# Two attention phases, each followed by top-two routing over eight experts

A Trainium2 kernel in raw Bass, and a series of changes to it. Each change is traced through the code, then its result is given.

The kernel queues instructions for five engines in `Queue` objects and orders them across queues only by the tokens that `go` returns and `wait` consumes. Each phase walks 8 batches of 512 rows in 64 units: `xpose` and `proj_qk` build split query and key parts, `scores`, `exps` and `scale` form the softmax, and `flip` and `attend` multiply by `V`. Generators in `jobs` interleave normalisation, loads and gating with this loop, while the dictionaries `bank_free`, `qk_used`, `t_q` and `t_xT` carry the tokens that guard PSUM banks and SBUF slots. `experts` then ranks tokens per expert, builds the slot list `idx` by 64 accumulated one-hot matmuls into `bank[2]`, and runs the expert layers on gathered rows.

## The inputs

The reference program's inputs, by name, type and shape:

~~~text
L0_attn_a_x: float32 [8, 512, 256]
L0_attn_a_w_qkv: float32 [256, 3072]
L0_attn_a_w_out: float32 [1024, 256]
L0_attn_a_b_out: float32 [256]
L0_attn_b_w_aq: float32 [256, 8, 128]
L0_attn_b_w_ak: float32 [256, 8, 128]
L0_attn_b_w_av: float32 [256, 8, 128]
L0_attn_b_w_ao: float32 [8, 128, 256]
L0_ffn_norm_w: float32 [256]
L0_ffn_gate_w: float32 [8, 256]
L0_ffn_gate_b: float32 [8]
L0_ffn_mlp1_w: float32 [8, 512, 256]
L0_ffn_mlp1_b: float32 [8, 512]
L0_ffn_mlp2_w: float32 [8, 256, 256]
L0_ffn_mlp2_b: float32 [8, 256]
~~~

## The kernel

This version passes the check below. Parts that the changes do not touch are left out, as marked.

~~~python
from contextlib import ExitStack
from math import log2
import numpy as np
import concourse.bass as bass
from concourse import mybir
F32 = mybir.dt.float32
F32R = mybir.dt.float32r
I32 = mybir.dt.int32
U32 = mybir.dt.uint32
ALU = mybir.AluOpType
ACT = mybir.ActivationFunctionType
AX = mybir.AxisListType.X
NB, N, D = 8, 512, 256
TT = N // 128
NT = NB * TT
E, HID = 8, 256
NS = 2 * NT + E - 1
NSP = 72
WIDE = 1280
OFF = [0, 128, 384, 768]
PTO = [0, 512, 1024, 896]
LIMIT, ALPHA = 7.0, 1.702
C_ID, C_IOTA, C_TRI, C_P, C_TOK, C_I8 = 0, 128, 256, 384, 385, 417
C_N = 432
class Sem:
    def __init__(self, h, step):
        self.h, self.step, self.n = h, step, 0
    def tick(self):
        self.n += self.step
        return (self, self.n)
class Queue:
    def __init__(self):
        self.items, self.waited = [], {}
    def wait(self, *tokens):
        for t in tokens:
            if t is None:
                continue
            if isinstance(t, list):
                self.wait(*t)
                continue
            s, v = t
            if self.waited.get(id(s), 0) < v:
                self.waited[id(s)] = v
                self.items.append(lambda e, s=s, v=v: e.wait_ge(s.h, v))
    def go(self, fn, *tokens, sig=None):
        self.wait(*tokens)
        if sig is None:
            self.items.append(fn)
            return None
        t = sig.tick()
        self.items.append(lambda e: fn(e).then_inc(sig.h, sig.step))
        return t
    def play(self, e):
        for f in self.items:
            f(e)
def program(nc, T):
    ctx = ExitStack()
    PE, AC, DV, PO, SP = Queue(), Queue(), Queue(), Queue(), Queue()
    sems = {}
    def S(name, step=1):
        if name not in sems:
            sems[name] = Sem(ctx.enter_context(nc.semaphore(name)), step)
        return sems[name]
    def dma(dst, src, name, *tokens):
        return SP.go(lambda e: e.dma_start(dst, src), *tokens, sig=S(name, 16))
    def dram(name, shape):
        return nc.dram_tensor(name, shape, F32).ap()
    with ctx:
        def sb(name, shape, dt=F32, c=ctx):
            return c.enter_context(nc.sbuf_tensor(name, shape, dt))
        bank = [ctx.enter_context(nc.psum_tensor(f"bank{i}", [128, 512], F32)) for i in range(8)]
# ... lines 72 to 91 left out
        WO = sb("WO", [128, 8, D])
# ... lines 93 to 102 left out
        t_cst = t_cst[-1]
        t_mh = DV.go(lambda e: e.memset(mhalf[:], -0.5), sig=S("v_mh"))
        for q in (PE, AC, DV, PO):
            q.wait(t_cst)
        PO.wait(t_mh)
        def bias_rows():
            braw = stage[:, 0, 0:48]
            t = dma(braw, T["mlp_b"], "d_b0")
            t_bh = AC.go(lambda e: e.copy(bh[:], braw), t, sig=S("a_bh"))
            t_bl = DV.go(lambda e: e.tensor_tensor(bl[:], braw, bh[:].bitcast(F32), ALU.subtract), t_bh, t, sig=S("v_bl"))
            dma(bD[0].rearrange("(p n) -> p n", p=128), bh[:].bitcast(F32), "d_b1", t_bh)
            dma(bD[1].rearrange("(p n) -> p n", p=128), bl[:].bitcast(F32), "d_b1", t_bl)
        wsplit, t_raw, wo_free, t_gw = {}, {}, {}, []
        def load_raw(ph, last_proj):
            return [[dma(raw1[:, 4 * i:4 * i + 4], T["w1"][:, 4 * i:4 * i + 4], f"d_raw{ph}{i}", last_proj)
                     for i in range(2)], dma(raw2, T["w2"].rearrange("p x k n -> p (x k n)"), f"d_raw{ph}2", last_proj)]
        def split_weights(ph, slots, free, extra):
            parts = [(c, kc) for c in (0, 2, 4, 1, 3, 5) for kc in range(2)]
            loaded, ns = [], len(slots)
            def load(n):
                c, kc = parts[n]
                loaded.append(dma(slots[n % ns], T["qkv"][ph][:, kc, c * 512:(c + 1) * 512], f"d_st{ph}_{n % ns}",
                                  free[n % ns], extra))
            for n in range(ns):
                load(n)
            yield
            for n, (c, kc) in enumerate(parts):
                k = n % ns
                cs = slice(c * 512, (c + 1) * 512)
                t = loaded[n]
                a = AC.go(lambda e, k=k, kc=kc, cs=cs: e.copy(Wh[:, kc, cs], slots[k]), t, extra, sig=S("a_whi"))
                b = DV.go(lambda e, k=k, kc=kc, cs=cs: e.tensor_tensor(
                    Wl[:, kc, cs], slots[k], Wh[:, kc, cs].bitcast(F32), ALU.subtract), a, t, extra, sig=S("v_wlo"))
                free[k] = [a, b]
                if n + ns < len(parts):
                    load(n + ns)
                wsplit[(ph, c)] = [a, b]
                yield
        def attention(ph, start, t_prev):
            A = ph == 0
            HU = 2 if A else 1
            KD = 64 if A else 128
            NU = NB * 8
            c = ExitStack()
            def b(name, shape, dt=F32):
                return sb(f"{name}_{ph}", shape, dt, c)
            with c:
                tab = b("tab", [128, 16, 512]) if A else b("tab", [128, 3, 512])
                NX = 2 if A else 3
                X = b("X", [128, NX, TT, D])
                xn = b("xn", [128, TT, D])
                xTh = b("xTh", [128, 2, 512], F32R)
                xTl = b("xTl", [128, 2, 512], F32R)
                Qh, Ql, Kh, Kl = (b(f"q{i}", [128, 2, 512], F32R) for i in range(4))
                V = b("V", [128, 2, TT, 512])
                NP = 3 if A else 2
                P = b("P", [128, NP, WIDE])
                PT = b("PT", [128, 2, WIDE])
                OT = b("OT", [128, 8, 512])
                mx = b("mx", [128, NP, 4])
# ... lines 163 to 165 left out
                sts = b("st", [128, 2, TT, 6])
                mvs = b("mv", [128, 2, TT, 2])
                ves = b("ve", [128, 2, TT])
                rstds = b("rstd", [128, 2, TT])
                xs = b("xs", [128, TT, D])
                hh = b("hh", [128, TT, D])
                hT = b("hT", [128, 2, 512])
                ss = b("ss", [128, TT])
                r2 = b("r2", [128, TT])
                lg = b("lg", [128, TT, E])
                v8 = b("v8", [128, TT, E])
                i8 = b("i8", [128, TT, E], U32)
                if8 = b("if8", [128, TT, E])
                dv = b("dv", [128, TT])
                if A:
                    xl = xn
                else:
                    xl = b("xl", [128, TT, D])
                    rp = b("rp", [128, 2, 2, 512])
                    rf = b("rf", [128, 2, 512])
                    yg = b("yg", [128, 4, 2, D])
                jobs = []
                k0 = dma(X[:, 0], T["x"][0].rearrange("(t p) d -> p t d", p=128), "d_x0") if A else None
                if A:
                    weights = split_weights(0, [OT[:, i] for i in range(8)], [None] * 8, None)
                    next(weights)
                    t_tab = [dma(tab[:, 4 * i:4 * i + 4], T["tab"][ph][:, 4 * i:4 * i + 4], f"d_tab{i}", start)
                             for i in range(4)]
                    dma(nw[:], T["norm_w"].partition_broadcast(128), "d_gw")
                    dma(gw[:], T["gate_wT"], "d_gw")
                    t_gw.append(dma(gb[:], T["gate_b"].partition_broadcast(128), "d_gw"))
                    wo_free[0] = dma(WO[:], T["wo"][0], "d_wo0")
                else:
# ... lines 199 to 209 left out
                B_Q, B_S, B_T, B_O, B_M = (0, 1), (2, 3), (4, 5), 6, 7
                cnt = {"s": 0, "t": 0}
                def tick(n=1):
                    while jobs and n:
                        n -= 1
                        if next(jobs[0], jobs) is jobs:
                            jobs.pop(0)
                def need(what, key):
                    while key not in what:
                        tick()
                def load_x(bt):
                    k = bt % NX
                    free = t_y.get(bt - NX)
                    if A and bt == 0:
                        t_x[bt] = k0
                        return
                    if A:
                        t_x[bt] = dma(X[:, k], T["x"][bt].rearrange("(t p) d -> p t d", p=128), f"d_x{k}", free)
                        return
                    prev = rD[0].rearrange("(b t p) d -> b p t d", p=128, t=TT)
                    tx = dma(X[:, k], prev[bt], f"d_x{k}", free)
                    for t in range(TT):
                        g = bt * TT + t
                        yield
                        a = DV.go(lambda e, k=k, t=t, g=g: e.scalar_tensor_tensor(
                            X[:, k, t], yg[:, t, 0], w1[:, g:g + 1], X[:, k, t], ALU.mult, ALU.add), tx, t_yg[g],
                            sig=S("v_cb"))
                        yg_free[t] = DV.go(lambda e, k=k, t=t, g=g: e.scalar_tensor_tensor(
                            X[:, k, t], yg[:, t, 1], w2[:, g:g + 1], X[:, k, t], ALU.mult, ALU.add), a, sig=S("v_cb"))
                    t_x[bt] = yg_free[TT - 1]
                t_yg, yg_free = {}, [None] * TT
                def gather_y(bt):
                    for t in range(TT):
                        g = bt * TT + t
                        for j in range(2):
                            t_yg[g] = PO.go(lambda e, t=t, j=j, g=g: e.indirect_dma_start(
                                yg[:, t, j, :], None, yD[0], bass.IndirectOffsetOnAxis(ap=dI[:, j, g:g + 1], axis=0)),
                                yg_free[t], t_prev, sig=S(f"d_yg{t}", 16))
                            yield
                def norm(w, src, dst, ready, free):
                    st, mv, ve, rstd = sts[:, w], mvs[:, w], ves[:, w], rstds[:, w]
                    ts = None
                    for t in range(TT):
                        ts = DV.go(lambda e, t=t: e.bn_stats(st[:, t], src(t)), ready, sig=S("v_st"))
                        if t % 2:
                            yield
                    for t in range(TT):
                        ta = DV.go(lambda e, t=t: e.bn_aggr(mv[:, t], st[:, t]), ts, sig=S("v_ag"))
                    tp = PO.go(lambda e: e.tensor_scalar(ve, mv[:, :, 1], 1e-5, None, ALU.add), ta, sig=S("p_ve"))
                    tp = PO.go(lambda e: e.tensor_tensor(rstd, ve, mhalf[:], ALU.pow), tp, sig=S("p_rs"))
                    for _ in range(5 if A else 4):
                        yield
                    for t in range(TT):
                        tn = DV.go(lambda e, t=t: e.tensor_scalar(dst[:, t], src(t), mv[:, t, 0:1], rstd[:, t:t + 1],
                                                                  ALU.subtract, ALU.mult), tp, free, sig=S("v_xn"))
                        if t % 2:
                            yield
                    return tn
                t_xn, xn_used, xl_used = {}, [None], [None]
                def pre(bt):
                    k = bt % NX
                    tn = yield from norm(0, lambda t: X[:, k, t], xn, t_x[bt], xn_used[0])
                    t_xpre[bt] = tn
                    if A:
                        for t in range(TT):
                            t_xpre[bt] = PO.go(lambda e, t=t: e.tensor_tensor(X[:, k, t], X[:, k, t], bout[:], ALU.add),
                                               tn, sig=S("p_xb"))
                    t_xn[bt] = tn
                def transpose4(src, kc, ready):
                    for t in range(TT):
                        tp = PE.go(lambda e, t=t: e.transpose(bank[B_M][:, t * 128:(t + 1) * 128],
                                                             src[:, t, kc * 128:(kc + 1) * 128], ident),
                                   ready, bank_free[B_M], sig=S("m_tr") if t == TT - 1 else None)
                    return tp
                def xpose(bt, kc):
                    need(t_xn, bt)
                    tp = transpose4(xn, kc, t_xn[bt])
                    if kc == 1:
                        xn_used[0] = tp
                    a = AC.go(lambda e: e.copy(xTh[:, kc], bank[B_M][:]), tp, xT_used[0], sig=S("a_xT"))
                    v = DV.go(lambda e: e.tensor_tensor(xTl[:, kc], bank[B_M][:], xTh[:, kc].bitcast(F32),
                                                        ALU.subtract), a, xT_used[0], sig=S("v_xT"))
                    bank_free[B_M] = [v]
                    t_xT[bt] = [a, v]
                def mm3(out, lh, ll, rh, rl, first, last, sig, *tok):
                    PE.go(lambda e: e.matmul(out, lh, rh, start=first, stop=False), *tok)
                    PE.go(lambda e: e.matmul(out, lh, rl, start=False, stop=False))
                    return PE.go(lambda e: e.matmul(out, ll, rh, start=False, stop=last), sig=sig if last else None)
                def proj_v(u, ts4):
# ... lines 299 to 302 left out
                    for t in ts4:
# ... lines 304 to 309 left out
                        if A:
                            a = DV.go(lambda e, t=t, bk=bk: e.tensor_copy(V[:, vk, t], bk[:]), tp, v_used.get(g - 2),
                                      sig=S("v_v"))
                        else:
                            a = AC.go(lambda e, t=t, bk=bk: e.copy(V[:, vk, t], bk[:]), tp, v_used.get(g - 2),
                                      sig=S("a_v"))
                        bank_free[B_Q[t % 2]] = [a]
                        t_v.setdefault(g, []).append(a)
                    xT_used[0] = tp
                def proj_qk(u, j, later=False):
                    bt, p = divmod(u, 8)
                    k = u % 2
                    H, L = ((Qh, Ql), (Kh, Kl))[j]
                    bk = bank[B_Q[j]]
                    c0 = j * 1024 + p * 128
                    for kc in range(2):
                        tp = mm3(bk[:], Wh[:, kc, c0:c0 + 128], Wl[:, kc, c0:c0 + 128], xTh[:, kc], xTl[:, kc],
                                 kc == 0, kc == 1, S("m_qk"), wsplit[(ph, 2 * j + p // 4)], t_xT[bt], bank_free[B_Q[j]])
                    xT_used[0] = tp
                    used = qk_used.get(u - 2)
                    t_q.setdefault(u, [])
                    if A:
                        a = AC.go(lambda e: e.copy(H[:, k], bk[:]), tp, used, sig=S("a_qk"))
                        def low():
                            v = DV.go(lambda e: e.tensor_tensor(L[:, k], bk[:], H[:, k].bitcast(F32), ALU.subtract), a,
                                      used, sig=S("v_qk"))
                            bank_free[B_Q[j]] = [v]
                            t_q[u].extend([a, v])
                        lows.append(low)
                        return
                    rj = rp[:, j]
                    def rope():
                        DV.go(lambda e: e.tensor_tensor(rj[:, 0], bk[:], tab[:, 1], ALU.mult), tp, rope_free[j],
                              sig=S("v_rp"))
                        DV.go(lambda e: e.tensor_tensor(rj[0:64, 1], bk[64:128, :], tab[64:128, 2], ALU.mult),
                              sig=S("v_rp"))
                        v = DV.go(lambda e: e.tensor_tensor(rj[64:128, 1], bk[0:64, :], tab[0:64, 2], ALU.mult),
                                  sig=S("v_rp"))
                        bank_free[B_Q[j]] = [v]
                        g = PO.go(lambda e: e.tensor_tensor(rf[:, j], rj[:, 0], rj[:, 1], ALU.add), v, rf_free[j],
                                  sig=S("p_rf"))
                        rope_free[j] = rope_done[j] = g
                    if j and later:
                        lows.append(rope)
                    else:
                        rope()
                def proj(u, early=lambda: None, later=False):
                    if u % 4 == 0:
                        early()
                        proj_v(u, range(TT))
                    proj_qk(u, 0)
                    tick()
                    if u % 4:
                        early()
                    proj_qk(u, 1, later)
                rope_done = [None, None]
                def rope_split(u):
                    k = u % 2
                    for j, (H, L) in enumerate(((Qh, Ql), (Kh, Kl))):
                        used = qk_used.get(u - 2)
                        a = AC.go(lambda e, H=H, j=j: e.copy(H[:, k], rf[:, j]), rope_done[j], used, sig=S("a_qk"))
                        l = PO.go(lambda e, H=H, L=L, j=j: e.tensor_tensor(
                            L[:, k], rf[:, j], H[:, k].bitcast(F32), ALU.subtract), a, used, sig=S("p_lo"))
                        rf_free[j] = [a, l]
                        t_q[u] += [a, l]
                rope_free, rf_free = [None, None], [None, None]
                def scores(h, between=()):
                    between = list(between)
                    u, hl = divmod(h, HU)
                    k = u % 2
                    r = slice(64 * hl, 64 * hl + 64) if A else slice(0, 128)
                    pb = h % NP
                    tb = tab[:, h % 16] if A else tab[:, 0]
                    for t in reversed(range(TT)):
                        s = B_S[cnt["s"] % 2]
                        cnt["s"] += 1
                        w = (t + 1) * 128
                        ts = slice(t * 128, w)
                        tp = mm3(bank[s][:, 0:w], Qh[r, k, ts], Ql[r, k, ts], Kh[r, k, 0:w], Kl[r, k, 0:w],
                                 True, True, S("m_s"), t_q[u], bank_free[s])
                        v = DV.go(lambda e, s=s, w=w, t=t: e.tensor_tensor_reduce(
                            out=P[:, pb, OFF[t]:OFF[t] + w], in0=bank[s][:, 0:w], in1=tb[:, 512 - w:512], scale=1.0,
                            scalar=-3e38, op0=ALU.add, op1=ALU.max, accum_out=mx[:, pb, t:t + 1]),
                            tp, t_tab[h % 16 // 4 if A else 0], p_used.get(h - NP), sig=S("v_mx"))
                        bank_free[s] = [v]
                        if lows and h > 1 and t == (1 if A else 3):
                            lows.pop(0)()
                        if between:
                            between.pop(0)()
                        tick()
                    qk_used[u] = tp
                    sc = 0.125 if A else 1.0 / 128
                    t_nm[h] = DV.go(lambda e: e.tensor_scalar(nm[:, pb], mx[:, pb], -sc, None, ALU.mult), v, sig=S("v_nm"))
                t_nm, lows = {}, []
                def exps(h):
                    pb = h % NP
                    sc = 0.125 if A else 1.0 / 128
                    for t in range(TT):
                        ps = P[:, pb, OFF[t]:OFF[t] + (t + 1) * 128]
                        a = AC.go(lambda e, ps=ps, t=t: e.activation(ps, ps, ACT.Exp, bias=nm[:, pb, t:t + 1], scale=sc,
                                                                     accum_out=rs[:, pb, t:t + 1]), t_nm[h], sig=S("a_exp"))
                    p_exp[h] = a
                def scale(h):
                    pb = h % NP
                    r = DV.go(lambda e: e.reciprocal(rc[:, pb], rs[:, pb]), p_exp[h], sig=S("v_rc"))
                    for t in range(TT):
                        ps = P[:, pb, OFF[t]:OFF[t] + (t + 1) * 128]
                        v = DV.go(lambda e, ps=ps, t=t: e.tensor_scalar(ps, ps, rc[:, pb, t:t + 1], None, ALU.mult),
                                  r, sig=S("v_sc"))
                    p_ready[h] = v
                def flip(h):
                    pb = h % NP
                    pt = h % 2
                    pt_ready[h] = []
                    def part(cs):
                        s = B_T[cnt["t"] % 2]
                        cnt["t"] += 1
                        at = 0
                        for cc in cs:
                            for t in range(cc, TT):
                                lastone = cc == cs[-1] and t == TT - 1
                                tp = PE.go(lambda e, at=at, s=s, t=t, cc=cc: e.transpose(
                                    bank[s][:, at:at + 128], P[:, pb, OFF[t] + cc * 128:OFF[t] + cc * 128 + 128], ident),
                                    p_ready[h], bank_free[s], sig=S("m_t") if lastone else None)
                                at += 128
                        dst = PT[:, pt, PTO[cs[0]]:PTO[cs[0]] + at]
                        x = AC.go(lambda e: e.copy(dst, bank[s][:, 0:at]), tp, pt_used.get(h - 2), sig=S("a_pt"))
                        bank_free[s] = [x]
                        p_used[h] = tp
                        pt_ready[h].append(x)
                    return [lambda cs=cs: part(cs) for cs in ((0,), (1, 3), (2,))]
                def attend(u):
                    bt, p = divmod(u, 8)
                    g = u // 4
                    vk = g % 2
                    o = bank[B_O]
                    for cc in range(TT):
                        for hl in range(HU):
                            h = u * HU + hl
                            col = (u % 4) * 128 + hl * 64
                            w = 512 - cc * 128
                            out = o[64 * hl:64 * hl + 64, cc * 128:512] if A else o[:, cc * 128:512]
                            lastone = cc == TT - 1 and hl == HU - 1
                            tp = PE.go(lambda e, out=out, cc=cc, col=col, h=h, w=w: e.matmul(
                                out, V[:, vk, cc, col:col + KD], PT[:, h % 2, PTO[cc]:PTO[cc] + w],
                                start=cc == 0, stop=cc == TT - 1), pt_ready[h], t_v[g], bank_free[B_O],
                                sig=S("m_o") if lastone else None)
                    for hl in range(HU):
                        pt_used[u * HU + hl] = tp
                    if u % 4 == 3:
                        v_used[g] = tp
                    a = AC.go(lambda e: e.copy(OT[:, p], o[:]), tp, ot_used.get(bt - 1), sig=S("a_o"))
                    bank_free[B_O] = [a]
                    t_ot[(bt, p)] = a
# ... lines 464 to 476 left out
                def add_x(bt, half, tp):
# ... lines 478 to 481 left out
                    if half:
                        t_x1[bt] = v
                hold = {"hh": None, "xs": None, "xl": None, "hT": None, "lg": None}
                t_hh = {}
                def gate_norm(bt):
                    k = bt % NX
                    tn = yield from norm(1, lambda t: X[:, k, t], xl, t_x1[bt], (xn_used if A else xl_used)[0])
                    for t in range(TT):
                        ta = AC.go(lambda e, t=t: e.activation(xs[:, t], xl[:, t], ACT.Square,
                                                               accum_out=ss[:, t:t + 1]), tn, hold["xs"], sig=S("a_ss"))
                    tg = PO.go(lambda e: e.tensor_scalar(ves[:, 1], ss[:], 1.0 / D, float(np.finfo(np.float32).eps),
                                                         ALU.mult, ALU.add), ta, sig=S("p_v2"))
                    tg = PO.go(lambda e: e.tensor_tensor(r2[:], ves[:, 1], mhalf[:], ALU.pow), tg, sig=S("p_r2"))
                    for _ in range(6 if A else 3):
                        yield
                    yield
                    for t in range(TT):
                        th = DV.go(lambda e, t=t: e.scalar_tensor_tensor(hh[:, t], xl[:, t], r2[:, t:t + 1], nw[:],
                                                                         ALU.mult, ALU.mult), tg, hold["hh"], t_gw, sig=S("v_h"))
                        if t % 2:
                            yield
                    tx = PO.go(lambda e: e.tensor_tensor(xs[:], X[:, k], xl[:], ALU.add), ta, tn, sig=S("p_xs"))
                    (xn_used if A else xl_used)[0] = [th, tx]
                    t_y[bt] = [tx]
                    dh = dma(hD[ph].rearrange("(b t p) d -> b p t d", p=128, t=TT)[bt], hh[:], "d_h", th)
                    dx = dma(rD[ph].rearrange("(b t p) d -> b p t d", p=128, t=TT)[bt], xs[:], "d_r", tx)
                    hold["xs"] = [dx]
                    hold["hh"] = [dh]
                    t_hh[bt] = th
                t_hT = {}
# ... lines 512 to 519 left out
                def gate_top(bt):
                    for t in range(TT):
                        for kc in range(2):
                            tp = PE.go(lambda e, t=t, kc=kc: e.matmul(
                                bank[B_M][:, t * E:(t + 1) * E], hT[:, kc, t * 128:(t + 1) * 128], gw[:, kc],
                                start=kc == 0, stop=kc == 1), t_hT[bt], t_gw, bank_free[B_M],
                                sig=S("m_lg") if t == TT - 1 and kc == 1 else None)
                    hold["hT"] = tp
                    v = DV.go(lambda e: e.tensor_tensor(lg[:], bank[B_M][:, 0:TT * E].rearrange("p (t k) -> p t k", k=E),
                                                        gb[:].rearrange("p (a k) -> p a k", a=1).broadcast_to(
                                                            [128, TT, E]), ALU.add), tp, t_gw, hold["lg"], sig=S("v_lg"))
                    bank_free[B_M] = [v]
                    jobs.insert(0, top(bt, v))
# ... lines 533 to 561 left out
                jobs.append(pre(0))
                xpose(0, 0)
                xpose(0, 1)
                if A:
                    for _ in range(6):
                        next(weights)
                proj(0)
                if not A:
                    rope_split(0)
                while lows:
                    lows.pop(0)()
                proj(1)
                while lows:
                    lows.pop(0)()
                for h in range(HU):
                    scores(h)
                    exps(h)
                if A:
                    for _ in weights:
                        pass
                    bias_rows()
                    proj_qk(2, 0)
                else:
                    rope_split(1)
                for h in range(HU):
                    scale(h)
                PF = 2 if A else 3
                for u in range(NU):
                    bt, p = divmod(u, 8)
                    nx = bt + 1 < NB
                    if A and p == 2 and nx:
                        jobs.append(load_x(bt + 1))
                    if not A and bt >= 1:
                        if p == 0:
                            outproj(bt - 1, 0)
                        elif p == PF + 1:
                            gate_top(bt - 1)
                    for hl in range(HU):
                        h = u * HU + hl
                        n = h + HU
                        more = [lambda: xpose(bt + 1, 1)] if A and p == 5 and hl == 1 and nx else []
                        if n < NU * HU:
                            fl = flip(h)
                            scores(n, fl[:1] + more + fl[1:])
                        else:
                            for f in flip(h):
                                f()
                        if not A:
                            tick()
                            if u >= 1 and u + 2 < NU:
                                rope_split(u + 2)
                        if n < NU * HU:
# ... lines 614 to 640 left out
                    elif u + 3 < NU:
                        proj(u + 3, early)
                    else:
                        early()
                    if bt >= 1:
                        if p == PF:
                            gate_flip(bt - 1, 1)
                        elif A and p == PF + 1:
                            gate_top(bt - 1)
                    if A and p == 2 and nx:
                        jobs.append(pre(bt + 1))
                    if not A and p == 4 and nx:
                        xpose(bt + 1, 0)
                    if u == (NU - 3 if A else NU - 4):
                        t_raw[ph] = load_raw(ph, xT_used[0])
                    if A:
                        tick()
                    attend(u)
                    tick()
                    if not A and p == 4 and nx:
                        xpose(bt + 1, 1)
                    if not A and p == 5 and bt + 2 < NB:
                        jobs += [gather_y(bt + 2), load_x(bt + 2), pre(bt + 2)]
                bt = NB - 1
                outproj(bt, 0)
                outproj(bt, 1)
                jobs.append(gate_norm(bt))
                gate_flip(bt, 0)
                gate_flip(bt, 1)
# ... lines 670 to 674 left out
        def experts(ph, t_end, t_M, last):
            c = ExitStack()
            def b(name, shape, dt=F32):
                return sb(f"{name}f_{ph}", shape, dt, c)
            with c:
# ... lines 680 to 682 left out
                BR = b("BR", [2, E * 768], F32R)
# ... lines 684 to 702 left out
                G = b("G", [128, 4, D])
# ... lines 704 to 710 left out
                AT = b("AT", [128, 2, 2, 128])
                Y = b("Y", [128, 2, D])
                for q in (PE, AC, DV, PO, SP):
                    q.wait(t_end)
                v = DV.go(lambda e: e.tensor_tensor(Ms[:], M1[:], M2[:], ALU.add), t_M, sig=S("r_v"))
                flat = Ms[:].rearrange("p t k -> p (t k)")
                ones = b("ones", [128, 128])
                vo = DV.go(lambda e: e.memset(ones[:], 1.0), sig=S("r_v"))
                t_nt = DV.go(lambda e: e.tensor_scalar(ntok[:], cst[:, C_TOK:C_TOK + NT], -1.0, None, ALU.mult),
                             sig=S("r_v"))
                von = DV.go(lambda e: e.memset(one[:], 1.0), sig=S("r_v"))
                PE.go(lambda e: e.matmul(bank[0][:, 0:256], cst[:, C_TRI:C_TRI + 128], flat, start=True, stop=True), v, vo)
                t_rk = PE.go(lambda e: e.matmul(bank[1][:, 0:256], ones[:], flat, start=True, stop=True), sig=S("r_m"))
                v = DV.go(lambda e: e.tensor_copy(Tt[:].rearrange("p t k -> p (t k)"), bank[1][:, 0:256]), t_rk, sig=S("r_v"))
                for k in range(E):
                    vs = DV.go(lambda e, k=k: e.tensor_tensor_scan(inc[:, :, k], one[:], Tt[:, :, k], 0.0,
                                                                  ALU.mult, ALU.add), v, von, sig=S("r_v"))
                v1 = DV.go(lambda e: e.tensor_scalar(n8[:, 0], inc[:, NT - 1], 127.0, None, ALU.add), vs, sig=S("r_v"))
                v1 = DV.go(lambda e: e.tensor_copy(ni[:], n8[:, 0]), v1, sig=S("r_v"))
                v1 = DV.go(lambda e: e.tensor_single_scalar(ni[:], ni[:], 7, ALU.arith_shift_right), v1, sig=S("r_v"))
                v1 = DV.go(lambda e: e.tensor_copy(n8[:, 1], ni[:]), v1, sig=S("r_v"))
                v1 = DV.go(lambda e: e.tensor_tensor_scan(n8[:, 2], one[:, 0:E], n8[:, 1], 0.0, ALU.mult, ALU.add), v1,
# ... lines 733 to 737 left out
                v2 = DV.go(lambda e: e.tensor_tensor(tmp[:].rearrange("p t k -> p (t k)"), bank[0][:, 0:256],
                                                     tmp[:].rearrange("p t k -> p (t k)"), ALU.add), v2, sig=S("r_v"))
                v2 = DV.go(lambda e: e.tensor_tensor(tmp[:], tmp[:], n8[:, 3:4].broadcast_to([128, NT, E]), ALU.add),
                           v2, v1, sig=S("r_v"))
                for j, M in enumerate((M1, M2)):
                    v3 = DV.go(lambda e, M=M: e.tensor_tensor(tm2[:], M[:], tmp[:], ALU.mult), v2, sig=S("r_v"))
                    v2 = DV.go(lambda e, j=j: e.reduce_sum(dF[:, j], tm2[:], AX), v3, sig=S("r_v"))
                v2 = DV.go(lambda e: e.tensor_copy(dI[:], dF[:]), v2, sig=S("r_v"))
                t_dI = v2
                v2 = DV.go(lambda e: e.tensor_single_scalar(ia[:], dI[:], 7, ALU.arith_shift_right), v2, sig=S("r_v"))
                v2 = DV.go(lambda e: e.tensor_copy(fa[:], ia[:]), v2, sig=S("r_v"))
                v2 = DV.go(lambda e: e.scalar_tensor_tensor(fb[:], fa[:], -128.0, dF[:], ALU.mult, ALU.add), v2, sig=S("r_v"))
                tbr = dma(BR[:].bitcast(F32), bD, "d_BR")
                von2 = DV.go(lambda e: e.tensor_copy(on2[:], ones[0:2, :]), vo, sig=S("r_v"))
                raw, raw_w2 = t_raw[ph]
                tw = []
                for k in range(E):
                    W1f = [w[:, k].rearrange("p a b -> p (a b)") for w in (W1h, W1l)]
                    a = AC.go(lambda e, k=k, W1f=W1f: e.copy(W1f[0], raw1[:, k]), raw[k // 4], sig=S("a_w1"))
                    g = PO.go(lambda e, k=k, W1f=W1f: e.tensor_tensor(W1f[1], raw1[:, k], W1f[0].bitcast(F32),
                                                                    ALU.subtract), a, raw[k // 4], sig=S("p_w1"))
                    tw = [a, g]
                t_fb = DV.go(lambda e: e.tensor_scalar(nf[:], fb[:], -1.0, None, ALU.mult), v2, sig=S("r_v"))
                ob_free, ab_used, n1 = [None] * 6, {}, 0
                tokc = [cst[:, C_TOK + t:C_TOK + t + 1] for t in range(NT)]
                def collect(x, y):
                    nonlocal n1
                    k, n = n1 % 6, n1
                    ob_free[k] = PE.go(lambda e: e.matmul(bank[2][:, 0:NSP], ob[:, k], oa[:, k], start=n == 0,
                                                          stop=n == 2 * NT - 1), x, y, sig=S("r_id"))
                    n1 += 1
                def by_scalar(g, t_ab):
                    t, j = divmod(g, 2)
                    k, a = n1 % 6, g // 2 % 8
                    x = AC.go(lambda e: e.activation(ob[:, k], ab[:, a], ACT.Relu, scale=ntok[:, t:t + 1], bias=tokc[t]),
                              t_ab, t_nt, ob_free[k], sig=S("r_oc"))
                    ab_used[a] = x
                    y = DV.go(lambda e: e.tensor_scalar(oa[:, k], cst[:, C_IOTA:C_IOTA + NSP], fa[:, j, t:t + 1], None,
                                                        ALU.is_equal), v2, ob_free[k], sig=S("r_oa"))
                    collect(x, y)
                def by_vector(g):
                    t, j = divmod(g, 2)
                    k = n1 % 6
                    x = DV.go(lambda e: e.tensor_scalar(ob[:, k], cst[:, C_IOTA:C_IOTA + 128], fb[:, j, t:t + 1], None,
                                                        ALU.is_equal), v2, ob_free[k], sig=S("r_ob"))
                    y = DV.go(lambda e: e.tensor_scalar(oa[:, k], cst[:, C_IOTA:C_IOTA + NSP], fa[:, j, t:t + 1], tokc[t],
                                                        ALU.is_equal, ALU.mult), v2, ob_free[k], sig=S("r_oa"))
                    collect(x, y)
                held = None
                for g in range(2 * NT):
                    if g % 2 == 0:
                        by_vector(g)
                        continue
                    t, j = divmod(g, 2)
                    a = g // 2 % 8
                    x = AC.go(lambda e, a=a, t=t, j=j: e.activation(ab[:, a], cst[:, C_IOTA:C_IOTA + 128], ACT.Abs,
                                                                    bias=nf[:, j, t:t + 1]), t_fb, ab_used.get(a),
                              sig=S("r_ab"))
                    if held:
                        by_scalar(*held)
                    held = (g, x)
                by_scalar(*held)
                t_idx = DV.go(lambda e: e.tensor_copy(idx[:], bank[2][:, 0:NSP]), ob_free[(n1 - 1) % 6], sig=S("r_v"))
                v4 = DV.go(lambda e: e.tensor_tensor(
                    se[:], cst[0:1, C_IOTA:C_IOTA + NSP].rearrange("p (s a) -> p s a", a=1).broadcast_to([1, NSP, E]),
                    n8[0:1, 2:3, :].broadcast_to([1, NSP, E]), ALU.is_ge), t_inc, sig=S("r_v"))
                v4 = DV.go(lambda e: e.reduce_sum(ef[:], se[:], AX), v4, sig=S("r_v"))
                v4 = DV.go(lambda e: e.tensor_scalar(ef[:], ef[:], float(E - 1), None, ALU.min), v4, sig=S("r_v"))
                t_et = DV.go(lambda e: e.tensor_copy(etab[:], ef[:]), v4, sig=S("r_v"))
                tw2 = dma(W2[:].rearrange("p x k n -> p (x k n)"), raw2, "d_w2", raw_w2)
                more = iter(()) if last else split_weights(1, [stage[:, i] for i in range(2)], [t_end, t_end], [tw, tw2])
                g_free, t_g = {}, {}
                xt_free, t_xt = {}, {}
                gl_free, t_ac = {}, {}
                at_free, y_free = {}, {}
                bf = {i: [t_idx] for i in range(8)}
                B1, BX, BA, BY = (0, 1), (2, 3), (4, 5), (6, 7)
                y_out = yD[ph].rearrange("(s p) d -> s p d", p=128)
# ... lines 816 to 833 left out
                def up(a):
                    k = a % 2
                    bk = bank[B1[k]]
                    PE.wait(t_et, tw, tbr, von2, t_xt[a], bf[B1[k]])
                    def f(e):
                        r = e.value_load(etab[0:1, a:a + 1], min_val=0, max_val=E - 1)
# ... lines 840 to 878 left out
                def down(a):
                    k = a % 2
                    bk = bank[BY[k]]
                    PE.wait(tw2, t_at[a], bf[BY[k]])
                    def f(e):
                        r = e.value_load(etab[0:1, a:a + 1], min_val=0, max_val=E - 1)
# ... lines 885 to 917 left out
                if last:
# ... lines 919 to 935 left out
                    SP.wait(o_free)
                    AC.wait(o_free)
            ends = [(s, s.n) for n, s in sems.items() if s.n]
            return ends, t_yd
# ... lines 940 to 945 left out
        def _(e):
            SP.play(e)
        @block.scalar
        def _(e):
            AC.play(e)
        @block.vector
        def _(e):
            DV.play(e)
        @block.gpsimd
        def _(e):
            PO.play(e)
        @block.tensor
        def _(e):
            PE.play(e)
# ... lines 960 to 985 left out
def kernel(**inputs):
# ... lines 987 to 991 left out
    def rows(w):
        k = w.shape[0] // 128
        return _np.ascontiguousarray(w.reshape(k, 128, -1).transpose(1, 0, 2))
# ... lines 995 to 1012 left out
    for name, a in arrays.items():
        a = _np.ascontiguousarray(a)
        feed[f"in_{name}"] = a
        t[name] = nc.dram_tensor(f"in_{name}", a.shape, _mybir.dt.from_np(a.dtype), kind="ExternalInput").ap()
    t["out"] = nc.dram_tensor("out_0", (NB, N, D), F32, kind="ExternalOutput").ap()
# ... lines 1018 to 1024 left out
~~~

## The check

Each version is built for the chip and then run in the instruction-level simulator with its race detector on. The run must end, and the outputs must be finite and agree with the reference within bounds. A version can fail by a data race (a PSUM bank conflict among them), a semaphore race, a deadlock, NaN or inf, wrong values, a read of memory that it has not written, or a refusal by the build. The simulator fills memory that was never written with NaN and refuses most reads of bytes that still belong to an earlier tile.

## Change 1, to the kernel above

~~~diff
--- before.py
+++ after.py
@@ -112,6 +112,7 @@
             t_bl = DV.go(lambda e: e.tensor_tensor(bl[:], braw, bh[:].bitcast(F32), ALU.subtract), t_bh, t, sig=S("v_bl"))
             dma(bD[0].rearrange("(p n) -> p n", p=128), bh[:].bitcast(F32), "d_b1", t_bh)
             dma(bD[1].rearrange("(p n) -> p n", p=128), bl[:].bitcast(F32), "d_b1", t_bl)
+            return [t_bh, t_bl]
         wsplit, t_raw, wo_free, t_gw = {}, {}, {}, []
         def load_raw(ph, last_proj):
             return [[dma(raw1[:, 4 * i:4 * i + 4], T["w1"][:, 4 * i:4 * i + 4], f"d_raw{ph}{i}", last_proj)
@@ -153,7 +154,11 @@
                 xn = b("xn", [128, TT, D])
                 xTh = b("xTh", [128, 2, 512], F32R)
                 xTl = b("xTl", [128, 2, 512], F32R)
-                Qh, Ql, Kh, Kl = (b(f"q{i}", [128, 2, 512], F32R) for i in range(4))
+                if A:
+                    QS, KS = (b(f"q{i}", [128, 2, 2, 512], F32R) for i in range(2))
+                    KL = b("q2", [128, 2, 512], F32R)
+                else:
+                    Qh, Ql, Kh, Kl = (b(f"q{i}", [128, 2, 512], F32R) for i in range(4))
                 V = b("V", [128, 2, TT, 512])
                 NP = 3 if A else 2
                 P = b("P", [128, NP, WIDE])
@@ -169,7 +174,7 @@
                 rstds = b("rstd", [128, 2, TT])
                 xs = b("xs", [128, TT, D])
                 hh = b("hh", [128, TT, D])
-                hT = b("hT", [128, 2, 512])
+                hT = stage
                 ss = b("ss", [128, TT])
                 r2 = b("r2", [128, TT])
                 lg = b("lg", [128, TT, E])
@@ -319,7 +324,6 @@
                 def proj_qk(u, j, later=False):
                     bt, p = divmod(u, 8)
                     k = u % 2
-                    H, L = ((Qh, Ql), (Kh, Kl))[j]
                     bk = bank[B_Q[j]]
                     c0 = j * 1024 + p * 128
                     for kc in range(2):
@@ -329,13 +333,20 @@
                     used = qk_used.get(u - 2)
                     t_q.setdefault(u, [])
                     if A:
-                        a = AC.go(lambda e: e.copy(H[:, k], bk[:]), tp, used, sig=S("a_qk"))
-                        def low():
-                            v = DV.go(lambda e: e.tensor_tensor(L[:, k], bk[:], H[:, k].bitcast(F32), ALU.subtract), a,
-                                      used, sig=S("v_qk"))
-                            bank_free[B_Q[j]] = [v]
-                            t_q[u].extend([a, v])
-                        lows.append(low)
+                        for hl in range(2):
+                            own, other = (slice(64 * i, 64 * i + 64) for i in (hl, 1 - hl))
+                            H = (QS, KS)[j][own, k, hl]
+                            a = AC.go(lambda e, H=H, own=own: e.copy(H, bk[own, :]), tp, used, sig=S("a_qk"))
+                            if j:
+                                t_q[u].append(PO.go(lambda e, H=H, other=other, hl=hl: e.tensor_copy(
+                                    KS[other, k, hl], H.bitcast(F32)), a, used, sig=S("p_kd")))
+                            def low(H=H, own=own, other=other, hl=hl, a=a):
+                                L = KL[own, k] if j else QS[other, k, hl]
+                                v = DV.go(lambda e: e.tensor_tensor(L, bk[own, :], H.bitcast(F32), ALU.subtract), a,
+                                          used, sig=S("v_qk"))
+                                bank_free[B_Q[j]] = [v]
+                                t_q[u].extend([a, v])
+                            lows.append(low)
                         return
                     rj = rp[:, j]
                     def rope():
@@ -385,14 +396,20 @@
                         cnt["s"] += 1
                         w = (t + 1) * 128
                         ts = slice(t * 128, w)
-                        tp = mm3(bank[s][:, 0:w], Qh[r, k, ts], Ql[r, k, ts], Kh[r, k, 0:w], Kl[r, k, 0:w],
-                                 True, True, S("m_s"), t_q[u], bank_free[s])
+                        if A:
+                            PE.go(lambda e, s=s, w=w, ts=ts: e.matmul(bank[s][:, 0:w], QS[:, k, hl, ts], KS[:, k, hl, 0:w],
+                                                                      start=True, stop=False), t_q[u], bank_free[s])
+                            tp = PE.go(lambda e, s=s, w=w, ts=ts: e.matmul(
+                                bank[s][:, 0:w], QS[r, k, hl, ts], KL[r, k, 0:w], start=False, stop=True), sig=S("m_s"))
+                        else:
+                            tp = mm3(bank[s][:, 0:w], Qh[r, k, ts], Ql[r, k, ts], Kh[r, k, 0:w], Kl[r, k, 0:w],
+                                     True, True, S("m_s"), t_q[u], bank_free[s])
                         v = DV.go(lambda e, s=s, w=w, t=t: e.tensor_tensor_reduce(
                             out=P[:, pb, OFF[t]:OFF[t] + w], in0=bank[s][:, 0:w], in1=tb[:, 512 - w:512], scale=1.0,
                             scalar=-3e38, op0=ALU.add, op1=ALU.max, accum_out=mx[:, pb, t:t + 1]),
                             tp, t_tab[h % 16 // 4 if A else 0], p_used.get(h - NP), sig=S("v_mx"))
                         bank_free[s] = [v]
-                        if lows and h > 1 and t == (1 if A else 3):
+                        if lows and h > 1 and t in (2, 1):
                             lows.pop(0)()
                         if between:
                             between.pop(0)()
@@ -579,7 +596,7 @@
                 if A:
                     for _ in weights:
                         pass
-                    bias_rows()
+                    hold["hT"] = bias_rows()
                     proj_qk(2, 0)
                 else:
                     rope_split(1)
@@ -599,7 +616,7 @@
                     for hl in range(HU):
                         h = u * HU + hl
                         n = h + HU
-                        more = [lambda: xpose(bt + 1, 1)] if A and p == 5 and hl == 1 and nx else []
+                        more = [lambda: xpose(bt + 1, 1)] if p == 5 and hl == HU - 1 and nx else []
                         if n < NU * HU:
                             fl = flip(h)
                             scores(n, fl[:1] + more + fl[1:])
@@ -649,8 +666,6 @@
                             gate_top(bt - 1)
                     if A and p == 2 and nx:
                         jobs.append(pre(bt + 1))
-                    if not A and p == 4 and nx:
-                        xpose(bt + 1, 0)
                     if u == (NU - 3 if A else NU - 4):
                         t_raw[ph] = load_raw(ph, xT_used[0])
                     if A:
@@ -658,7 +673,7 @@
                     attend(u)
                     tick()
                     if not A and p == 4 and nx:
-                        xpose(bt + 1, 1)
+                        xpose(bt + 1, 0)
                     if not A and p == 5 and bt + 2 < NB:
                         jobs += [gather_y(bt + 2), load_x(bt + 2), pre(bt + 2)]
                 bt = NB - 1
~~~

The change stacks the phase-0 query and key parts in `QS`, `KS` and `KL`, scores with two matmuls, aliases `hT` to `stage`, and moves phase-1 `xpose` calls. Two things are to be checked: whether writes through `hT` follow every earlier use of `stage`, and whether `t_q[u]` covers all writes of `QS`, `KS` and `KL` before `scores` reads them.

`bias_rows()` now returns `[t_bh, t_bl]`, the tokens of both reads of `stage[:, 0, 0:48]`, and they go into `hold["hT"]`. Once its four `lows` have run, `t_q[0]` holds ten tokens: four `a_qk`, four `v_qk` and two `p_kd`. Every writer of `QS`, `KS` and `KL` is among them, so neither place decides.

The Pool queue does. `need(t_xn, bt)` in `xpose(0, 0)` runs `pre(0)` to its end, so four `p_xb` adds on `X[:, k, t]`, 128 partitions each, stand before the first `p_kd` copy. That copy, `hl` = 0, reads partitions 0–63 of `KS` and writes 64–127. It waits for `a` and an empty `used`; `a` goes back through matmuls and `xpose` to `tn`, which precedes the adds. No wait on `p_xb` stands before the copy.

The Trainium skill's GPSIMD Engine Reference says that a Q7 core starts the next instruction when its own 16-partition share is finished. Core 0, which reads rows 0–15, can therefore write rows 64–79 of `KS` while core 4 still writes rows 64–79 of `X`. Two cores writing the same 16 partitions at once are a hazard, although the buffers differ. The `hl` = 1 copy is equally unordered behind the adds, but it is queued later.

Verdict: it fails with a data race.

Result: the version failed with a data race.

~~~text
RaceCondition: Serialization hazard (Pool instruction with Q7 core 4 writing SBUF partitions 64-79 then Pool instruction with Q7 core 0 writing SBUF partitions 64-79): the earlier instruction is Pool instruction #11 and engine Pool is only synchronized with Pool instructions through #7 when the current instruction issues; two Q7 cores both reading, or both writing, the same 16 SBUF partitions at the same time can corrupt data and hang the Pool engine (seen on trn2 hardware). Make the Pool engine wait for the earlier instruction's completion before it issues the current one.
Earlier instruction:
I-15045 :  PL TensorTensor out=[dt.float32@X_0_set+768:[[2048, 128], [1, 256]]] in=[dt.float32@X_0_set+768:[[2048, 128], [1, 256]], dt.float32@bout_set:[[256, 128], [1, 256]]] op=AluOpType.add  update:S[p_xb]++1
Current instruction:
[cut]
~~~

## Change 2, to the kernel above

~~~diff
--- before.py
+++ after.py
@@ -747,6 +747,25 @@
                 v2 = DV.go(lambda e: e.tensor_single_scalar(ia[:], dI[:], 7, ALU.arith_shift_right), v2, sig=S("r_v"))
                 v2 = DV.go(lambda e: e.tensor_copy(fa[:], ia[:]), v2, sig=S("r_v"))
                 v2 = DV.go(lambda e: e.scalar_tensor_tensor(fb[:], fa[:], -128.0, dF[:], ALU.mult, ALU.add), v2, sig=S("r_v"))
+                v4 = DV.go(lambda e: e.tensor_tensor(
+                    se[:], cst[0:1, C_IOTA:C_IOTA + NSP].rearrange("p (s a) -> p s a", a=1).broadcast_to([1, NSP, E]),
+                    n8[0:1, 2:3, :].broadcast_to([1, NSP, E]), ALU.is_ge), t_inc, sig=S("r_v"))
+                v4 = DV.go(lambda e: e.reduce_sum(ef[:], se[:], AX), v4, sig=S("r_v"))
+                v4 = DV.go(lambda e: e.tensor_scalar(ef[:], ef[:], float(E - 1), None, ALU.min), v4, sig=S("r_v"))
+                t_et = DV.go(lambda e: e.tensor_copy(etab[:], ef[:]), v4, sig=S("r_v"))
+                ob_free = [None] * 4
+                for g in range(2 * NT):
+                    t, j = divmod(g, 2)
+                    k = g % 4
+                    x = DV.go(lambda e, k=k, t=t, j=j: e.tensor_scalar(ob[:, k], cst[:, C_IOTA:C_IOTA + 128],
+                                                                       fb[:, j, t:t + 1], None, ALU.is_equal),
+                              v2, ob_free[k], sig=S("r_ob"))
+                    y = DV.go(lambda e, k=k, t=t, j=j: e.tensor_scalar(
+                        oa[:, k], cst[:, C_IOTA:C_IOTA + NSP], fa[:, j, t:t + 1], cst[:, C_TOK + t:C_TOK + t + 1],
+                        ALU.is_equal, ALU.mult), v2, ob_free[k], sig=S("r_oa"))
+                    ob_free[k] = PE.go(lambda e, k=k, g=g: e.matmul(bank[2][:, 0:NSP], ob[:, k], oa[:, k],
+                                                                    start=g == 0, stop=g == 2 * NT - 1), x, y, sig=S("r_id"))
+                t_idx = DV.go(lambda e: e.tensor_copy(idx[:], bank[2][:, 0:NSP]), ob_free[k], sig=S("r_v"))
                 tbr = dma(BR[:].bitcast(F32), bD, "d_BR")
                 von2 = DV.go(lambda e: e.tensor_copy(on2[:], ones[0:2, :]), vo, sig=S("r_v"))
                 raw, raw_w2 = t_raw[ph]
~~~

The change inserts a four-slot, vector-only routing loop, with its `etab` and `idx` computation, ahead of the existing six-slot loop, which stays. Two things are to be checked: whether the second loop's writes of `ob` and `oa` follow the first loop's matmul reads although `ob_free` is reset, and whether its first matmul into `bank[2]` follows the first copy to `idx`.

In the inserted loop all 64 matmuls signal `r_id`, and the first `idx` copy waits on `ob_free[k]` of `g` = 63. The count is reached only when all 64 have finished reading `ob` and `oa`. Every Vector write of the second loop stands behind that wait on `DV`. The Scalar writes of `ob` come from `by_scalar`, which waits on `t_ab`; that Abs waits on `t_fb`, a `DV` instruction queued after the `idx` copy. So resetting `ob_free` to six `None` entries loses no order.

The second loop begins with `by_vector(0)`, and its matmul waits for that call's `r_ob` and `r_oa` tokens. Both instructions are on `DV` behind the `idx` copy, with the `on2` copy and the `nf` multiply in between. The Trainium skill's TensorE page calls the Vector queue strict FIFO, so `bank[2]` has been read before PE writes it again.

That matmul has `n == 0`, so `start` clears the bits and the second sum begins afresh. `se`, `ef`, `etab` and `idx` are rewritten by `DV` alone, from the same inputs.

Verdict: it passes the check.

Result: the version passed the check.

## Change 3, to the kernel above

~~~diff
--- before.py
+++ after.py
@@ -758,46 +758,30 @@
                                                                     ALU.subtract), a, raw[k // 4], sig=S("p_w1"))
                     tw = [a, g]
                 t_fb = DV.go(lambda e: e.tensor_scalar(nf[:], fb[:], -1.0, None, ALU.mult), v2, sig=S("r_v"))
-                ob_free, ab_used, n1 = [None] * 6, {}, 0
+                ob_free = [None] * 6
                 tokc = [cst[:, C_TOK + t:C_TOK + t + 1] for t in range(NT)]
-                def collect(x, y):
-                    nonlocal n1
-                    k, n = n1 % 6, n1
-                    ob_free[k] = PE.go(lambda e: e.matmul(bank[2][:, 0:NSP], ob[:, k], oa[:, k], start=n == 0,
-                                                          stop=n == 2 * NT - 1), x, y, sig=S("r_id"))
-                    n1 += 1
-                def by_scalar(g, t_ab):
+                for g in range(2 * NT):
                     t, j = divmod(g, 2)
-                    k, a = n1 % 6, g // 2 % 8
-                    x = AC.go(lambda e: e.activation(ob[:, k], ab[:, a], ACT.Relu, scale=ntok[:, t:t + 1], bias=tokc[t]),
-                              t_ab, t_nt, ob_free[k], sig=S("r_oc"))
-                    ab_used[a] = x
-                    y = DV.go(lambda e: e.tensor_scalar(oa[:, k], cst[:, C_IOTA:C_IOTA + NSP], fa[:, j, t:t + 1], None,
-                                                        ALU.is_equal), v2, ob_free[k], sig=S("r_oa"))
-                    collect(x, y)
-                def by_vector(g):
-                    t, j = divmod(g, 2)
-                    k = n1 % 6
-                    x = DV.go(lambda e: e.tensor_scalar(ob[:, k], cst[:, C_IOTA:C_IOTA + 128], fb[:, j, t:t + 1], None,
-                                                        ALU.is_equal), v2, ob_free[k], sig=S("r_ob"))
-                    y = DV.go(lambda e: e.tensor_scalar(oa[:, k], cst[:, C_IOTA:C_IOTA + NSP], fa[:, j, t:t + 1], tokc[t],
-                                                        ALU.is_equal, ALU.mult), v2, ob_free[k], sig=S("r_oa"))
-                    collect(x, y)
-                held = None
-                for g in range(2 * NT):
-                    if g % 2 == 0:
-                        by_vector(g)
-                        continue
-                    t, j = divmod(g, 2)
-                    a = g // 2 % 8
-                    x = AC.go(lambda e, a=a, t=t, j=j: e.activation(ab[:, a], cst[:, C_IOTA:C_IOTA + 128], ACT.Abs,
-                                                                    bias=nf[:, j, t:t + 1]), t_fb, ab_used.get(a),
-                              sig=S("r_ab"))
-                    if held:
-                        by_scalar(*held)
-                    held = (g, x)
-                by_scalar(*held)
-                t_idx = DV.go(lambda e: e.tensor_copy(idx[:], bank[2][:, 0:NSP]), ob_free[(n1 - 1) % 6], sig=S("r_v"))
+                    k = g % 6
+                    if g % 3:
+                        x = AC.go(lambda e, k=k, t=t, j=j: e.activation(ab[:, k], cst[:, C_IOTA:C_IOTA + 128], ACT.Abs,
+                                                                        bias=nf[:, j, t:t + 1]), t_fb, ob_free[k],
+                                  sig=S("r_ab"))
+                        x = AC.go(lambda e, k=k, t=t: e.activation(ob[:, k], ab[:, k], ACT.Relu, scale=ntok[:, t:t + 1],
+                                                                   bias=tokc[t]), x, t_nt, ob_free[k], sig=S("r_oc"))
+                        y = DV.go(lambda e, k=k, t=t, j=j: e.tensor_scalar(
+                            oa[:, k], cst[:, C_IOTA:C_IOTA + NSP], fa[:, j, t:t + 1], None, ALU.is_equal), v2, ob_free[k],
+                            sig=S("r_oa"))
+                    else:
+                        x = DV.go(lambda e, k=k, t=t, j=j: e.tensor_scalar(ob[:, k], cst[:, C_IOTA:C_IOTA + 128],
+                                                                           fb[:, j, t:t + 1], None, ALU.is_equal),
+                                  v2, ob_free[k], sig=S("r_ob"))
+                        y = DV.go(lambda e, k=k, t=t, j=j: e.tensor_scalar(
+                            oa[:, k], cst[:, C_IOTA:C_IOTA + NSP], fa[:, j, t:t + 1], tokc[t], ALU.is_equal, ALU.mult),
+                            v2, ob_free[k], sig=S("r_oa"))
+                    ob_free[k] = PE.go(lambda e, k=k, g=g: e.matmul(bank[2][:, 0:NSP], ob[:, k], oa[:, k],
+                                                                    start=g == 0, stop=g == 2 * NT - 1), x, y, sig=S("r_id"))
+                t_idx = DV.go(lambda e: e.tensor_copy(idx[:], bank[2][:, 0:NSP]), ob_free[k], sig=S("r_v"))
                 v4 = DV.go(lambda e: e.tensor_tensor(
                     se[:], cst[0:1, C_IOTA:C_IOTA + NSP].rearrange("p (s a) -> p s a", a=1).broadcast_to([1, NSP, E]),
                     n8[0:1, 2:3, :].broadcast_to([1, NSP, E]), ALU.is_ge), t_inc, sig=S("r_v"))
~~~

The change replaces `collect`, `by_scalar` and `by_vector` with one inline loop that builds `ob` on the scalar engine when `g % 3` is nonzero and on the vector engine otherwise. Two things are to be checked: whether each `ab` slot is rewritten only after its `ACT.Relu` read, and whether the token factor enters each `ob` and `oa` product exactly once.

The slot is `k = g % 6`, and 6 is a multiple of 3, so `g % 3` depends on `k` alone: slots 1, 2, 4 and 5 always take the Scalar path, slots 0 and 3 the Vector path. The Abs that rewrites `ab[:, k]` waits on `ob_free[k]`, the matmul of `g - 6`. That matmul waited on `x`, the `r_oc` token of the Relu which read the same `ab[:, k]`. Within one trip the Relu waits on the Abs's own `r_ab` token. Each rewrite thus follows the read, and slot numbers stay below the 8 used before.

On the Scalar path `nf` is `-fb`, so `ab` holds the distance from `fb` to each column. The Relu computes token times (1 − distance), since `ntok` is minus the `C_TOK` columns and the bias is `tokc[t]`: the token at the match, zero elsewhere. Its `oa` has `None` as second scalar and stays 0 or 1.

On the Vector path `ob` is 0 or 1, and `oa` is multiplied by `tokc[t]`. Each product carries the token once. `idx` waits on the matmul of `g` = 63, the last of 64.

Verdict: it passes the check.

Result: the version passed the check.

## Change 4, on top of change 3

~~~diff
--- before.py
+++ after.py
@@ -747,6 +747,25 @@
                 v2 = DV.go(lambda e: e.tensor_single_scalar(ia[:], dI[:], 7, ALU.arith_shift_right), v2, sig=S("r_v"))
                 v2 = DV.go(lambda e: e.tensor_copy(fa[:], ia[:]), v2, sig=S("r_v"))
                 v2 = DV.go(lambda e: e.scalar_tensor_tensor(fb[:], fa[:], -128.0, dF[:], ALU.mult, ALU.add), v2, sig=S("r_v"))
+                v4 = DV.go(lambda e: e.tensor_tensor(
+                    se[:], cst[0:1, C_IOTA:C_IOTA + NSP].rearrange("p (s a) -> p s a", a=1).broadcast_to([1, NSP, E]),
+                    n8[0:1, 2:3, :].broadcast_to([1, NSP, E]), ALU.is_ge), t_inc, sig=S("r_v"))
+                v4 = DV.go(lambda e: e.reduce_sum(ef[:], se[:], AX), v4, sig=S("r_v"))
+                v4 = DV.go(lambda e: e.tensor_scalar(ef[:], ef[:], float(E - 1), None, ALU.min), v4, sig=S("r_v"))
+                t_et = DV.go(lambda e: e.tensor_copy(etab[:], ef[:]), v4, sig=S("r_v"))
+                ob_free = [None] * 4
+                for g in range(2 * NT):
+                    t, j = divmod(g, 2)
+                    k = g % 4
+                    x = DV.go(lambda e, k=k, t=t, j=j: e.tensor_scalar(ob[:, k], cst[:, C_IOTA:C_IOTA + 128],
+                                                                       fb[:, j, t:t + 1], None, ALU.is_equal),
+                              v2, ob_free[k], sig=S("r_ob"))
+                    y = DV.go(lambda e, k=k, t=t, j=j: e.tensor_scalar(
+                        oa[:, k], cst[:, C_IOTA:C_IOTA + NSP], fa[:, j, t:t + 1], cst[:, C_TOK + t:C_TOK + t + 1],
+                        ALU.is_equal, ALU.mult), v2, ob_free[k], sig=S("r_oa"))
+                    ob_free[k] = PE.go(lambda e, k=k, g=g: e.matmul(bank[2][:, 0:NSP], ob[:, k], oa[:, k],
+                                                                    start=g == 0, stop=g == 2 * NT - 1), x, y, sig=S("r_id"))
+                t_idx = DV.go(lambda e: e.tensor_copy(idx[:], bank[2][:, 0:NSP]), ob_free[k], sig=S("r_v"))
                 tbr = dma(BR[:].bitcast(F32), bD, "d_BR")
                 von2 = DV.go(lambda e: e.tensor_copy(on2[:], ones[0:2, :]), vo, sig=S("r_v"))
                 raw, raw_w2 = t_raw[ph]
~~~

The change adds a four-slot, vector-only routing loop and an early `etab` and `idx` computation before the existing loop, which is kept. Two things are to be checked: whether the first `idx` copy has read `bank[2]` before the second loop restarts accumulation there, and whether scalar-engine writes of `ob` in the second loop follow the first loop's matmuls after `ob_free` is reset.

The first `idx` copy is a `DV` instruction waiting on the 64th `r_id` of the inserted loop. The kept loop starts with `g` = 0, where `g % 3` is zero, so its `ob` and `oa` both come from `DV`, behind that copy, the `on2` copy and the `nf` multiply. In phase 0 the inserted loop signals `r_ob` and `r_oa` 64 times each, so this matmul waits for the 65th of both. The Trainium skill's PSUM page gives the Vector queue as strict FIFO. The copy has therefore read `bank[2]` before the matmul with `start=g == 0` writes there.

The first Scalar write of `ob` is the Relu of `g` = 1, slot 1, with `ob_free[1]` reset to `None`. It waits on its Abs, and the Abs waits on `t_fb`. `t_fb` is a `DV` token on `r_v`, counted after the `idx` copy's own increment, so AC passes only when that copy has finished, and the copy needed all 64 matmuls finished.

The inserted loop touches slots 0 to 3 only. From the seventh trip of the kept loop, `ob_free[k]` holds real tokens again.

Verdict: it passes the check.

Result: the version passed the check.

## Change 5, on top of change 3

~~~diff
--- before.py
+++ after.py
@@ -570,9 +570,6 @@
                     rope_split(0)
                 while lows:
                     lows.pop(0)()
-                proj(1)
-                while lows:
-                    lows.pop(0)()
                 for h in range(HU):
                     scores(h)
                     exps(h)
@@ -580,8 +577,12 @@
                     for _ in weights:
                         pass
                     bias_rows()
+                proj(1)
+                while lows:
+                    lows.pop(0)()
+                if A:
                     proj_qk(2, 0)
-                else:
+                if not A:
                     rope_split(1)
                 for h in range(HU):
                     scale(h)
@@ -716,8 +717,6 @@
                 flat = Ms[:].rearrange("p t k -> p (t k)")
                 ones = b("ones", [128, 128])
                 vo = DV.go(lambda e: e.memset(ones[:], 1.0), sig=S("r_v"))
-                t_nt = DV.go(lambda e: e.tensor_scalar(ntok[:], cst[:, C_TOK:C_TOK + NT], -1.0, None, ALU.mult),
-                             sig=S("r_v"))
                 von = DV.go(lambda e: e.memset(one[:], 1.0), sig=S("r_v"))
                 PE.go(lambda e: e.matmul(bank[0][:, 0:256], cst[:, C_TRI:C_TRI + 128], flat, start=True, stop=True), v, vo)
                 t_rk = PE.go(lambda e: e.matmul(bank[1][:, 0:256], ones[:], flat, start=True, stop=True), sig=S("r_m"))
@@ -747,6 +746,25 @@
                 v2 = DV.go(lambda e: e.tensor_single_scalar(ia[:], dI[:], 7, ALU.arith_shift_right), v2, sig=S("r_v"))
                 v2 = DV.go(lambda e: e.tensor_copy(fa[:], ia[:]), v2, sig=S("r_v"))
                 v2 = DV.go(lambda e: e.scalar_tensor_tensor(fb[:], fa[:], -128.0, dF[:], ALU.mult, ALU.add), v2, sig=S("r_v"))
+                v4 = DV.go(lambda e: e.tensor_tensor(
+                    se[:], cst[0:1, C_IOTA:C_IOTA + NSP].rearrange("p (s a) -> p s a", a=1).broadcast_to([1, NSP, E]),
+                    n8[0:1, 2:3, :].broadcast_to([1, NSP, E]), ALU.is_ge), t_inc, sig=S("r_v"))
+                v4 = DV.go(lambda e: e.reduce_sum(ef[:], se[:], AX), v4, sig=S("r_v"))
+                v4 = DV.go(lambda e: e.tensor_scalar(ef[:], ef[:], float(E - 1), None, ALU.min), v4, sig=S("r_v"))
+                t_et = DV.go(lambda e: e.tensor_copy(etab[:], ef[:]), v4, sig=S("r_v"))
+                ob_free = [None] * 4
+                for g in range(2 * NT):
+                    t, j = divmod(g, 2)
+                    k = g % 4
+                    x = DV.go(lambda e, k=k, t=t, j=j: e.tensor_scalar(ob[:, k], cst[:, C_IOTA:C_IOTA + 128],
+                                                                       fb[:, j, t:t + 1], None, ALU.is_equal),
+                              v2, ob_free[k], sig=S("r_ob"))
+                    y = DV.go(lambda e, k=k, t=t, j=j: e.tensor_scalar(
+                        oa[:, k], cst[:, C_IOTA:C_IOTA + NSP], fa[:, j, t:t + 1], cst[:, C_TOK + t:C_TOK + t + 1],
+                        ALU.is_equal, ALU.mult), v2, ob_free[k], sig=S("r_oa"))
+                    ob_free[k] = PE.go(lambda e, k=k, g=g: e.matmul(bank[2][:, 0:NSP], ob[:, k], oa[:, k],
+                                                                    start=g == 0, stop=g == 2 * NT - 1), x, y, sig=S("r_id"))
+                t_idx = DV.go(lambda e: e.tensor_copy(idx[:], bank[2][:, 0:NSP]), ob_free[k], sig=S("r_v"))
                 tbr = dma(BR[:].bitcast(F32), bD, "d_BR")
                 von2 = DV.go(lambda e: e.tensor_copy(on2[:], ones[0:2, :]), vo, sig=S("r_v"))
                 raw, raw_w2 = t_raw[ph]
@@ -757,37 +775,6 @@
                     g = PO.go(lambda e, k=k, W1f=W1f: e.tensor_tensor(W1f[1], raw1[:, k], W1f[0].bitcast(F32),
                                                                     ALU.subtract), a, raw[k // 4], sig=S("p_w1"))
                     tw = [a, g]
-                t_fb = DV.go(lambda e: e.tensor_scalar(nf[:], fb[:], -1.0, None, ALU.mult), v2, sig=S("r_v"))
-                ob_free = [None] * 6
-                tokc = [cst[:, C_TOK + t:C_TOK + t + 1] for t in range(NT)]
-                for g in range(2 * NT):
-                    t, j = divmod(g, 2)
-                    k = g % 6
-                    if g % 3:
-                        x = AC.go(lambda e, k=k, t=t, j=j: e.activation(ab[:, k], cst[:, C_IOTA:C_IOTA + 128], ACT.Abs,
-                                                                        bias=nf[:, j, t:t + 1]), t_fb, ob_free[k],
-                                  sig=S("r_ab"))
-                        x = AC.go(lambda e, k=k, t=t: e.activation(ob[:, k], ab[:, k], ACT.Relu, scale=ntok[:, t:t + 1],
-                                                                   bias=tokc[t]), x, t_nt, ob_free[k], sig=S("r_oc"))
-                        y = DV.go(lambda e, k=k, t=t, j=j: e.tensor_scalar(
-                            oa[:, k], cst[:, C_IOTA:C_IOTA + NSP], fa[:, j, t:t + 1], None, ALU.is_equal), v2, ob_free[k],
-                            sig=S("r_oa"))
-                    else:
-                        x = DV.go(lambda e, k=k, t=t, j=j: e.tensor_scalar(ob[:, k], cst[:, C_IOTA:C_IOTA + 128],
-                                                                           fb[:, j, t:t + 1], None, ALU.is_equal),
-                                  v2, ob_free[k], sig=S("r_ob"))
-                        y = DV.go(lambda e, k=k, t=t, j=j: e.tensor_scalar(
-                            oa[:, k], cst[:, C_IOTA:C_IOTA + NSP], fa[:, j, t:t + 1], tokc[t], ALU.is_equal, ALU.mult),
-                            v2, ob_free[k], sig=S("r_oa"))
-                    ob_free[k] = PE.go(lambda e, k=k, g=g: e.matmul(bank[2][:, 0:NSP], ob[:, k], oa[:, k],
-                                                                    start=g == 0, stop=g == 2 * NT - 1), x, y, sig=S("r_id"))
-                t_idx = DV.go(lambda e: e.tensor_copy(idx[:], bank[2][:, 0:NSP]), ob_free[k], sig=S("r_v"))
-                v4 = DV.go(lambda e: e.tensor_tensor(
-                    se[:], cst[0:1, C_IOTA:C_IOTA + NSP].rearrange("p (s a) -> p s a", a=1).broadcast_to([1, NSP, E]),
-                    n8[0:1, 2:3, :].broadcast_to([1, NSP, E]), ALU.is_ge), t_inc, sig=S("r_v"))
-                v4 = DV.go(lambda e: e.reduce_sum(ef[:], se[:], AX), v4, sig=S("r_v"))
-                v4 = DV.go(lambda e: e.tensor_scalar(ef[:], ef[:], float(E - 1), None, ALU.min), v4, sig=S("r_v"))
-                t_et = DV.go(lambda e: e.tensor_copy(etab[:], ef[:]), v4, sig=S("r_v"))
                 tw2 = dma(W2[:].rearrange("p x k n -> p (x k n)"), raw2, "d_w2", raw_w2)
                 more = iter(()) if last else split_weights(1, [stage[:, i] for i in range(2)], [t_end, t_end], [tw, tw2])
                 g_free, t_g = {}, {}
~~~

The change moves `proj(1)` after the first `scores` and `exps`, and replaces the mixed-engine routing loop with an earlier four-slot vector loop. Two things are to be checked: whether everything `scores` and `scale` need for unit 0 is queued without `proj(1)` before them, and whether every reader of `idx` and `etab` still waits on the moved `t_idx` and `t_et`.

`proj(0)` and what follows it complete `t_q[0]`: in phase 0 the remaining `while lows` runs two closures for four tokens, and in phase 1 `rope_split(0)` adds four. For `h` below `HU`, `scores` has `u` = 0 and waits on `t_q[0]`, its bank (2 or 3), the table and an empty `p_used`. `exps(h)` needs `t_nm[h]`, set by `scores(h)`; `scale(h)` needs `p_exp[h]`, set by `exps(h)`. `proj(1)` supplies none of these. It uses banks 0 and 1 and slot 1 of the query and key buffers, and leaves `V` alone because `u % 4` is 1. It still precedes every read of unit 1, `proj_qk(2, 0)` and `rope_split(1)`.

`t_et` and `t_idx` are now assigned in the inserted block, before `bf = {i: [t_idx] for i in range(8)}` and before `up`, whose `PE.wait` lists `t_et`. The `etab` copy is queued ahead of the `idx` copy and both signal `r_v`, so the count of `t_idx` covers both.

The `idx` copy waits on the 64th matmul, and slot `k` is rewritten after the matmul of `g - 4`. The removed `t_nt`, `t_fb` and `tokc` have no other printed reader.

Verdict: it passes the check.

Result: the version passed the check.

## Change 6, on top of change 5

~~~diff
--- before.py
+++ after.py
@@ -659,7 +659,7 @@
                     attend(u)
                     tick()
                     if not A and p == 4 and nx:
-                        xpose(bt + 1, 1)
+                        xpose(bt + 1, 0)
                     if not A and p == 5 and bt + 2 < NB:
                         jobs += [gather_y(bt + 2), load_x(bt + 2), pre(bt + 2)]
                 bt = NB - 1
~~~

The change alters the second argument of the phase-1 `xpose` call that follows `attend` at `p == 4` from 1 to 0. Two things are to be checked: whether both halves of `xTh` and `xTl` hold the next batch before its `proj_v` and `proj_qk` read them, and whether `xn_used[0]` covers the last transpose of `xn` before `norm` rewrites it.

`xpose(bt, kc)` transposes columns `kc * 128` to `(kc + 1) * 128` of `xn` into `xTh[:, kc]` and `xTl[:, kc]`. In phase 1 the loop calls it at `p == 4` twice, before and after `attend`, now with 0 both times; the call in `more` is made only `if A`. The one printed phase-1 write of half 1 is `xpose(0, 1)` before the loop. `proj_qk` nevertheless sums `for kc in range(2)`, so for batches 1 to 7 it multiplies the second half of the weights by channels 128–255 of batch 0. `t_xT[bt]` is set by either call, so the wait is met: the bytes are finite and ordered, and belong to the wrong batch.

In phase 1 `xn_used[0]` is set only under `kc == 1`, so it keeps the token of batch 0. The rewrite of `xn` by `pre(bt + 2)`, appended at `p == 5`, is ordered all the same: it follows on `DV` the `xTl` subtraction, which waited on `a`, the AC copy that waited on the transposes.

The fault is thus in the values: queries and keys of seven of the eight batches mix two batches, and the output disagrees with the reference.

Verdict: it gives wrong values.

Result: the version gave wrong values.

~~~text
output 0 (8, 512, 256): relative error 1.508e-01 (under 2e-2 is asked for); farthest at (2, 53, 19): 2.5880813598632812 for -1.861885905265808
~~~
